# A change to a kernel

A Trainium2 kernel in raw Bass. Each change is traced through the code before it is run; then its result is given, and at the end why.

## The inputs

From the reference program:

~~~python
kernel_name = 'mk_gnn_ffn_d1_gnn_r8_944a0f'
~~~

The reference program's inputs, by name, type and shape:

~~~text
x: float32 [1250, 512]
src: int32 [40000]
dst: int32 [40000]
L0_gnn_W1: float32 [512, 256]
L0_gnn_b1: float32 [256]
L0_gnn_W2: float32 [256, 512]
L0_gnn_b2: float32 [512]
L0_ffn_W_gate: float32 [512, 8]
L0_ffn_b_gate: float32 [8]
L0_ffn_W_thr: float32 [512, 1]
L0_ffn_b_thr: float32 [1]
L0_ffn_W_exp: float32 [8, 512, 512]
L0_ffn_b_exp: float32 [8, 512]
~~~

## The kernel

This version passes the check below. Parts that the changes do not touch are left out, as marked.

~~~python
from contextlib import ExitStack
import concourse.bass as bass
from concourse import mybir
ALU = mybir.AluOpType
ACT = mybir.ActivationFunctionType
AX_X = mybir.AxisListType.X
F32 = mybir.dt.float32
F16 = mybir.dt.float16
I32 = mybir.dt.int32
I16 = mybir.dt.int16
ds = bass.ds
LN_EPS = 1e-5
MAX_THRESHOLD = 0.25
WSCALE = 64.0
def gnn_moe(nc, x, src, dst, W1, b1, W2, b2, Wg, bg, Wt, bt, We, be, out):
    N, D = x.shape
    C = W1.shape[1]
    NE = src.shape[0]
    EXP = We.shape[0]
    TILES = 10
    R = N // TILES
    KD = D // 128
    KC = C // 128
    EP = 125
    GJ = 4
    ROWS = NE // (EP * GJ)
    CH = ROWS * GJ
    WIN = 12
    HI = 10
    LO = 125
    SW = HI * LO
    POS = WIN * HI
    SEG = 126
    SEGS = 2
    HOT = SEGS * SEG
    REC = 2 * SEGS
    SHIFT = 128 - SEG
    NG = 54
    NV = 2 * NG
    CAP = 6
    RINGS = 5
    LAG = 5
    SUM_LAG = 7
    FIXED = ((1, 2, (6, 6)), (2, 1, (4, 4)))
    LOOP = ((1, (5, 5), 0), (2, (4, 4), 0), (3, (6,), 11), (4, (5,), 9), (5, (4,), 7), (10, (6,), 5), (13, (5,), 4),
            (30, (4,), 3), (NG - 1, (3,), 2), (NG, (2,), 0))
    FRONT = max(behind for g, parts, behind in LOOP)
    PADS = max(n * sum(parts) for g, n, parts in FIXED) + 2 * max(sum(parts) + behind for g, parts, behind in LOOP)
    CHUNKS = FRONT + CH + PADS
    WORD = 4096
    ROUND = 12582912.0
    G1 = EXP + 1
    BANK = 512
    assert R * TILES == N and SW == N and CH * EP == NE and LO == R and POS <= SEG and LO <= SEG
# ... lines 55 to 57 left out
    with ExitStack() as ctx:
        def sb(name, shape, dt=F32):
            return ctx.enter_context(nc.sbuf_tensor(name, shape, dt))
        def sem(name):
            return ctx.enter_context(nc.semaphore(name))
        ps_g = ctx.enter_context(nc.psum_tensor("ps_g", [128, 5 * BANK], F32))
        ps_w = [ctx.enter_context(nc.psum_tensor(f"ps_w{i}", [128, BANK], F32)) for i in range(2)]
        ps_a = ctx.enter_context(nc.psum_tensor("ps_a", [128, BANK], F32))
        g_view = ps_g[:, 0:KC * SW].rearrange("p (c s) -> p c s", c=KC)
        RING = 4
# ... lines 68 to 71 left out
        YS = len(ps_y)
        ps_first = ps_exp + [ps_w[0][0:R, :], ps_a[0:R, :], ps_w[1][0:R, :]]
        FIRST_AT = (0, 1, 2, 3, 4, 5, 6, 0, 1, 4)
        FILL_AT = TILES - RING
        PAIRS = TILES // 2
        UNITS = PAIRS * (EXP - 1)
        H = D // 2
        ps_y4 = [ps_g[:, 4 * BANK:5 * BANK], ps_g[:, 3 * BANK:4 * BANK], ps_a[:, :], ps_w[1][:, :]]
        ps_x3 = [ps_g[:, 2 * BANK:3 * BANK], ps_g[:, 0:BANK], ps_g[:, BANK:2 * BANK]]
        Y_AFTER = (1, 4, 6, 7)
        X_AFTER = (3, 8, 9)
        ps_spare = ps_w[0]
        BLOCKS = 7
# ... lines 85 to 89 left out
        TABLE = (NV - 4) * POS + SEG
        PIECE = 700
        PIECES = -(-TABLE // PIECE)
        PIECES_AHEAD = 5
# ... lines 94 to 103 left out
        ones = sb("ones", [128, 128])
# ... lines 105 to 108 left out
        b1_all = sb("b1_all", [R, C])
        b1_col = sb("b1_col", [128, KC])
        b1_wide = sb("b1_wide", [128, KC, R])
# ... lines 112 to 139 left out
        HOTS = 8
# ... lines 141 to 147 left out
        XTS = 4
# ... lines 149 to 152 left out
        counts = [sb(f"counts{i}", [128, 2 * LO]) for i in range(RINGS)]
        late = sb("late", [128, 4 * SW])
        a_t = [late[0:R, i * SW:(i + 1) * SW] for i in range(3)]
# ... lines 156 to 162 left out
        KB = 3 * EXP
# ... lines 164 to 170 left out
        W_GROUPS = ((0, 4), (4, 8), (8, TILES))
# ... lines 172 to 174 left out
        S_SLOTS = 3
# ... lines 176 to 207 left out
        w1_in, b1_in, w2_in, b2_in = sem("w1_in"), sem("b1_in"), sem("w2_in"), sem("b2_in")
# ... lines 209 to 220 left out
        r_scaled, b1_ready, b2_done, b2_ready = sem("r_scaled"), sem("b1_ready"), sem("b2_done"), sem("b2_ready")
# ... lines 222 to 225 left out
        win_done, win_out = sem("win_done"), sem("win_out")
        win_moved = [sem(f"win_moved{q}") for q in range(RINGS)]
        a_summed = sem("a_summed")
        g_done = sem("g_done")
# ... lines 230 to 245 left out
        mask_ready, be_hi_done, be_ready, bias_zeroed = sem("mask_ready"), sem("be_hi_done"), sem("be_ready"), sem("bias_zeroed")
        w_hi_done, w_3_ready, w_turned, w_t_ready, bias_done = (sem("w_hi_done"), sem("w_3_ready"), sem("w_turned"),
                                                                sem("w_t_ready"), sem("bias_done"))
        ln1_warm = sem("ln1_warm")
        CONSTS = 9
        SLOTS = TILES
        NORM_AT = {0: 2, 1: 4, 2: 5, 3: 6, 4: 7}
        RSTD_AT = {1: 0, 3: 1, 5: 2, 6: 3, 7: 4}
        MOMENTS_AHEAD = 4
        LAST_SLOT = {2: 0, 4: 1, 5: 2, 6: 3, 7: 4, 8: 5, 9: 6}
        turn_bank = [ps_g[:, (3 + k) * BANK:(4 + k) * BANK] for k in range(2)]
        r_bank = [ps_g[0:R, (1 + k) * BANK:(1 + k) * BANK + C] for k in range(2)]
        mean_bank = ps_g[:, 2 * BANK:2 * BANK + C]
        G_PARTS = ((0, 1), (1, 5), (5, TILES))
        SUMS_AT = {9: 0, 10: 1, 11: 2}
        tokens = [slice(i * R, (i + 1) * R) for i in range(TILES)]
        def windows_of(g):
            return (2 * g,) if g in (0, 1, NG - 1) else (2 * g, 2 * g + 1)
        def row_of(v):
            return WIN * (v // 2) if v < 4 else WIN * (v - 2)
        def fixed_of(g):
            return next(((n, tuple((0, m) for m in parts)) for end, n, parts in FIXED if g < end), (0, ()))
        def loop_of(g):
            parts = next(parts for end, parts, behind in LOOP if g < end)
            return tuple((s, m) for s in range(len(windows_of(g))) for m in parts)
        def size_of(parts):
            return sum(m for s, m in parts if s == 0)
        def stage_of(g):
            return g + sum(n for end, n, parts in FIXED if end <= g)
        def hot_at(stage, p):
            return 2 * (stage % 4) + p
        def group_rows(fill, *rows):
            a = 0
            for end, parts, behind in LOOP:
                n, ahead = sum(parts), fixed_of(a)[0] * size_of(fixed_of(a)[1])
                value_of = {"add_a": (n - 1) / 2.0 - CH - ahead, "add_b": (n - 1) / 2.0 - CH - ahead - behind, "first_b": float(behind),
                            "inv": 1.0 / n, "size": float(n * REC * WORD), "base": float((FRONT + CH + ahead) * REC * (WORD + 1))}
                for row, name in rows:
                    fill(row, value_of[name], a, end)
                a = end
        def behind_of(g):
            return next(behind for end, parts, behind in LOOP if g < end)
        def table_part(g):
            return -(-(row_of(windows_of(g)[-1]) * HI + SEG) // PIECE)
        MOVES, MOVED, MOVED_BY, LAST = [], [], {}, {}
# ... lines 291 to 299 left out
            MOVES.append(moves)
            total[g % RINGS] += 16 * len(moves)
            MOVED.append(total[g % RINGS])
            for s, a, z, tile, at in moves:
                LAST[tile] = g
                MOVED_BY[tile] = list(total)
        def moved(eng, tile):
            for q in range(RINGS):
                eng.wait_ge(win_moved[q], MOVED_BY[tile][q])
        PRODUCT, READ = {}, {}
        for t in range(UNITS + 1):
            for name, u in (("P1", t), ("P7", t - 1), ("P2", t), ("P3", t - 1), ("P6", t), ("P4", t - 1), ("P5", t)):
                if 0 <= u < UNITS:
# ... lines 313 to 316 left out
        def expert_of(u):
            return 1 + u // PAIRS
        block = ctx.enter_context(nc.Block())
        @block.sync
        def _(sp):
            sp.dma_start(dst_i[:, :, :], dst.rearrange("(g j e) -> g j e", j=GJ, e=EP)).then_inc(dst_in, 16)
            sp.dma_start(src_i[:, :, :], src.rearrange("(g j e) -> g j e", j=GJ, e=EP)).then_inc(src_in, 16)
            for j in range(TILES // 2):
                if j == 1:
                    sp.dma_start(w1_sb[:, :, :], W1.rearrange("(k p) c -> p k c", p=128)).then_inc(w1_in, 16)
                sp.dma_start(x_sb[0:112, 2 * j:2 * j + 2, :],
                             x[2 * j * R:(2 * j + 2) * R, :].rearrange("(t p) d -> p t d", p=R)[0:112, :, :]).then_inc(x_in[j], 16)
            sp.dma_start(b1_all[:, :], b1.partition_broadcast(R)).then_inc(b1_in, 16)
            sp.dma_start(b1_col[:, :], b1.rearrange("(c p) -> p c", p=128), allow_slow_non_contiguous=True).then_inc(b1_in, 16)
            def load_expert(e):
                sp.dma_start(stage[e % 2][:, :].rearrange("p (k f) -> p k f", k=KD),
                             We[e, :, :].rearrange("(k p) f -> p k f", p=128)).then_inc(we_in[e % 2], 16)
            sp.dma_start(w2_sb[:, :, :], W2.rearrange("(k p) c -> p k c", p=128)).then_inc(w2_in, 16)
            sp.dma_start(b2_sb[:, :], b2.partition_broadcast(R)).then_inc(b2_in, 16)
            sp.dma_start(wg_sb[:, :, 0:EXP], Wg.rearrange("(k p) c -> p k c", p=128)).then_inc(wg_in, 16)
            sp.dma_start(wg_sb[:, :, EXP:G1], Wt.rearrange("(k p) c -> p k c", p=128),
                         allow_slow_non_contiguous=True).then_inc(wg_in, 16)
            sp.dma_start(bg_sb[:, 0:EXP], bg.partition_broadcast(R)).then_inc(bg_in, 16)
            sp.dma_start(bg_sb[:, EXP:G1], bt.partition_broadcast(R)).then_inc(bg_in, 16)
            load_expert(0)
            load_expert(1)
            begun = 2
            for g in range(NG):
                q = g % RINGS
                sp.wait_ge(win_out, g + 1)
                for s, a, z, tile, at in MOVES[g]:
                    if tile > begun:
                        begun = tile
                        sp.wait_ge(g_done, tile - 2)
                        sp.wait_ge(a_summed, max(tile - 3, 1))
                    sp.dma_start(a_t[tile % 3][at:at + z - a, :].rearrange("p (h l) -> p h l", h=HI),
                                 counts[q][SHIFT + a * HI:SHIFT + z * HI, s * LO:(s + 1) * LO]).then_inc(win_moved[q], 16)
            sp.wait_ge(we_lo_done, 1)
            load_expert(2)
            sp.wait_ge(y_done, TILES)
            for r in range(3):
                sp.dma_start(be_in3[r * EXP:(r + 1) * EXP, :], be[:, :]).then_inc(be_in, 16)
            for e in range(3, EXP):
                sp.wait_ge(wb_lo_done, BLOCKS * (e - 2))
                load_expert(e)
            for u in range(UNITS - PAIRS, UNITS):
                for name, i in (("P3", 2 * (u % PAIRS)), ("P4", 2 * (u % PAIRS) + 1)):
                    sp.wait_ge(acc_step, READ[name, u])
                    sp.dma_start(out[i * R:i * R + 112, :], x_sb[0:112, i, :]).then_inc(out_sent, 16)
            sp.wait_ge(out_sent, 32 * TILES)
        @block.gpsimd
        def _(pool):
            nc.gpsimd.memset(ident[:, :], 0.0).then_inc(const_base, 1)
            nc.gpsimd.memset(ones[:, :], 1.0).then_inc(const_ready, 1)
            nc.gpsimd.memset(eps[:, :], LN_EPS).then_inc(const_ready, 1)
            nc.gpsimd.iota(base_row[:, 0:4], pattern=[[WIN, 2], [2 * N, 2]], base=0, channel_multiplier=0,
# ... lines 373 to 392 left out
            def fill(row, value, a, z):
                nc.gpsimd.memset(row[:, a:z], value).then_inc(rows_ready, 1)
# ... lines 395 to 402 left out
            def block_sums(e):
                w = stage[e % 2][:, :].rearrange("p (k f) -> p k f", k=KD)
                b11, b12, b21, b22 = w[:, 0:2, 0:H], w[:, 0:2, H:D], w[:, 2:4, 0:H], w[:, 2:4, H:D]
                pool.wait_ge(we_in[e % 2], 16 * (e // 2 + 1))
                pool.wait_ge(wb_lo_done, BLOCKS * (e - 1))
                nc.gpsimd.tensor_tensor(t_sum[:, T1 - T1, :, :], b12, b11, ALU.subtract).then_inc(t_added, 1)
                nc.gpsimd.tensor_tensor(t_sum[:, T3 - T1, :, :], b22, b12, ALU.subtract).then_inc(t_added, 1)
                pool.wait_ge(t_added, 4 * (e - 1) + 1)
                nc.gpsimd.tensor_tensor(t_sum[:, T2 - T1, :, :], b22, t_sum[:, T1 - T1, :, :], ALU.subtract).then_inc(t_added, 1)
                pool.wait_ge(t_added, 4 * (e - 1) + 3)
                nc.gpsimd.tensor_tensor(t_sum[:, T4 - T1, :, :], b21, t_sum[:, T2 - T1, :, :], ALU.subtract).then_inc(t_added, 1)
# ... lines 414 to 440 left out
        def _(act):
            def load_rest(k, a, z):
                act.dma_start(x_sb[112:R, a:z, :], x.rearrange("(t p) d -> p t d", p=R)[112:R, a:z, :]).then_inc(x_rest[k], 16)
            act.wait_ge(const_ready, 2)
            nc.scalar.activation(std1[:, 0:1], eps[0:R, :], ACT.Sqrt).then_inc(ln1_warm, 1)
            def moments(i):
                act.wait_ge(x_in[i // 2], 16)
                act.wait_ge(x_rest[min(i // 2, 1)], 16)
                nc.scalar.activation(moment_out[:, :], x_sb[:, i, :], ACT.Copy, scale=-1.0 / D,
                                     accum_out=minus_mean1[:, i:i + 1]).then_inc(ln1_mean, 1)
                act.wait_ge(ln1_mean, i + 1)
                nc.scalar.activation(moment_out[:, :], x_sb[:, i, :], ACT.Square, bias=minus_mean1[:, i:i + 1], scale=1.0,
                                     accum_out=squares1[:, i:i + 1]).then_inc(ln1_squares, 1)
                act.wait_ge(ln1_squares, i + 1)
                nc.scalar.activation(std1[:, i:i + 1], squares1[:, i:i + 1], ACT.Sqrt, bias=eps[0:R, :], scale=1.0 / D).then_inc(ln1_std, 1)
            def turned(i):
                act.wait_ge(x_turned, i + 1)
                if i >= XTS:
                    act.wait_ge(r_done, i - XTS + 1)
                nc.scalar.activation(x_t[i % XTS][:, :, :], turn_bank[i % 2].rearrange("p (k t) -> p k t", k=KD)[:, :, 0:R],
                                     ACT.Copy).then_inc(x_t_ready, 1)
            def rectified(i):
                act.wait_ge(r_done, i + 1)
                act.wait_ge(ln1_rstd, i // 2 + 1)
                nc.scalar.activation(r_sb[:, i, :], r_bank[i % 2], ACT.Copy, scale=rstd1[:, i:i + 1]).then_inc(r_scaled, 1)
            def block_out(g):
                q = g % RINGS
                if g >= RINGS:
                    act.wait_ge(win_moved[q], MOVED[g - RINGS])
                act.wait_ge(win_done, g + 1)
                cols = LO * len(windows_of(g))
                nc.scalar.activation(counts[q][:, 0:cols], ps_w[g % 2][:, 0:cols], ACT.Copy).then_inc(win_out, 1)
            def table(k):
                a, z = k * PIECE, min((k + 1) * PIECE, TABLE)
                nc.scalar.activation(places_all[:, a:z], places_all[:, 0:z - a], ACT.Identity, bias=piece_base[:, k:k + 1],
                                     scale=1.0).then_inc(places_ready, 1)
            load_rest(0, 0, 2)
            load_rest(1, 2, TILES)
            act.wait_ge(places_ready, 2)
            for k in range(1, 1 + PIECES_AHEAD):
                table(k)
            act.wait_ge(self_base, 2)
            act.wait_ge(const_ready, CONSTS)
            for a in (0, WIN):
                at = LO if a == 0 else 2 * LO + WIN
                nc.scalar.activation(self_lo[0:2 * WIN, at:at + WIN], ident[0:2 * WIN, a:a + WIN], ACT.Copy).then_inc(self_ready, 1)
            key_view = keys[:, FRONT * REC:(FRONT + CH) * REC].rearrange("p (c t) -> p c t", t=REC)
            act.wait_ge(keys_turned, 1)
            nc.scalar.activation(key_view[:, :, 0:2], ps_w[0][0:EP, 0:CH].unsqueeze(2).broadcast_to([EP, CH, 2]),
                                 ACT.Copy).then_inc(keys_placed, 1)
            act.wait_ge(keys_turned, 2)
            nc.scalar.activation(key_view[:, :, 2:REC], ps_w[1][0:EP, 0:CH].unsqueeze(2).broadcast_to([EP, CH, 2]),
                                 ACT.Copy).then_inc(keys_placed, 1)
            turned(0)
            turned(1)
            for i in range(MOMENTS_AHEAD):
                moments(i)
            turned(2)
            turned(3)
            for k in range(SLOTS):
                if k + MOMENTS_AHEAD < TILES:
                    moments(k + MOMENTS_AHEAD)
                if k > 0:
                    rectified(k - 1)
                if k + XTS < TILES:
                    turned(k + XTS)
                if k in LAST_SLOT:
                    block_out(LAST_SLOT[k])
            rectified(TILES - 1)
            act.wait_ge(b1_in, 32)
            nc.scalar.activation(b1_all[:, :], b1_all[:, :], ACT.Copy, scale=-1.0).then_inc(b1_ready, 1)
            for c in range(KC):
                nc.scalar.activation(b1_wide[:, c, :], ones[:, 0:R], ACT.Copy, scale=b1_col[:, c:c + 1]).then_inc(b1_ready, 1)
            def high_blocks(e, n):
                w = stage[e % 2][:, :].rearrange("p (k f) -> p k f", k=KD)
                hi = wb_hi[e % 2]
                if n == 0:
                    act.wait_ge(we_in[e % 2], 16 * (e // 2 + 1))
                    if e == 2:
                        act.wait_ge(exp_done, TILES)
                    if e > 2:
                        act.wait_ge(product_done, PRODUCT["P4", PAIRS * (e - 2) - 1])
                    nc.scalar.activation(hi[:, B11, :, :], w[:, 0:2, 0:H], ACT.Copy, scale=WSCALE).then_inc(wb_hi_done, 1)
                if n == 1:
                    nc.scalar.activation(hi[:, B21:B22 + 1, :, :].rearrange("p q k f -> p k q f"),
                                         w[:, 2:4, :].rearrange("p k (q f) -> p k q f", q=2), ACT.Copy, scale=WSCALE).then_inc(wb_hi_done, 1)
                if n == 2:
                    act.wait_ge(t_added, 4 * e)
                    nc.scalar.activation(hi[:, T1:T4 + 1, :, :], t_sum[:, :, :, :], ACT.Copy, scale=WSCALE).then_inc(wb_hi_done, 1)
            for g in range(max(LAST_SLOT.values()) + 1, NG):
                block_out(g)
                if PIECES_AHEAD + g - max(LAST_SLOT.values()) < PIECES:
                    table(PIECES_AHEAD + g - max(LAST_SLOT.values()))
                if g in (38, 40, 42):
                    high_blocks(1, (g - 38) // 2)
                if g == 33:
                    act.wait_ge(we_in[0], 16)
                    nc.scalar.activation(we_hi, stage[0][:, :], ACT.Copy, scale=WSCALE).then_inc(we_hi_done, 1)
                if g == 35:
                    act.wait_ge(wg_in, 32)
                    nc.scalar.activation(wg_2[:, :, 0:G1], wg_sb[:, :, :], ACT.Copy, scale=WSCALE).then_inc(wg_hi_done, 1)
            act.wait_ge(g_done, TILES)
            for a, z in G_PARTS:
                nc.scalar.activation(g_sb[:, :, a * R:z * R], g_view[:, :, a * R:z * R], ACT.Copy).then_inc(g_out, 1)
            def deviation(i):
                act.wait_ge(ln2_mv, i + 1)
                nc.scalar.activation(std2[:, i:i + 1], mv2[:, i, 1:2], ACT.Sqrt, bias=eps[0:R, :], scale=1.0).then_inc(ln2_std, 1)
            def norm(i):
                act.wait_ge(ln2_shift, i + 1)
                if i >= 2:
                    act.wait_ge(xn2_turned, i - 1)
                nc.scalar.activation(xn[i % 2][:, :], x_sb[:, i, :], ACT.Identity, bias=shift2[:, i:i + 1],
                                     scale=rstd2[:, i:i + 1]).then_inc(xn2_ready, 1)
            def turn(i):
                act.wait_ge(xn2_turned, i + 1)
                turned_x = ps_t[i % 2][:, :].rearrange("p (k t) -> p k t", k=KD)[:, :, 0:R]
                nc.scalar.activation(xt[:, :, tokens[i]], turned_x, ACT.Copy).then_inc(xt_ready, 1)
                nc.scalar.activation(xhi[:, :, tokens[i]], turned_x, ACT.Copy).then_inc(xhi_ready, 1)
            def high_sums(j):
                act.wait_ge(s_pads, 1 + S_SLOTS)
                act.wait_ge(s_added, 4 * (j + 1))
                nc.scalar.activation(s_hi[:, j, :, :, :], s_sum[j % S_SLOTS], ACT.Copy).then_inc(s_hi_done, 1)
# ... lines 563 to 597 left out
        def _(dve):
            def fill(row, value, a, z):
                nc.vector.memset(row[:, a:z], value).then_inc(rows_ready, 1)
# ... lines 601 to 661 left out
            def rstd(j):
                dve.wait_ge(ln1_std, 2 * j + 2)
                nc.vector.reciprocal(rstd1[:, 2 * j:2 * j + 2], std1[:, 2 * j:2 * j + 2]).then_inc(ln1_rstd, 1)
            def centre():
                dve.wait_ge(w1_mean, 1)
                nc.vector.scalar_tensor_tensor(out=w1_sb[:, :, :], in0=mean_bank.unsqueeze(1).broadcast_to([128, KD, C]),
                                               scalar=-1.0 / D, in1=w1_sb[:, :, :], op0=ALU.mult, op1=ALU.add).then_inc(w1_ready, 1)
            def first_norm(n):
                if n == 0:
                    centre()
                if n in RSTD_AT:
                    rstd(RSTD_AT[n])
            def places_of(v, n):
                base = places_all[0:EP, 0:SEG]
                return bass.AP(base.tensor, base.offset, [list(base.ap[0]), [0, n], [row_of(v) * HI, SEGS], [2, SEG // 2], [1, 2]])
            def compare(g):
                word = dve.snap(word_reg)
                dve.wait_ge(places_ready, 1 + table_part(g))
                if g == 0:
                    dve.wait_ge(pads_ready, 2)
                windows = windows_of(g)
                def one_step(stage, parts, k, ahead):
                    for p, (s, n) in enumerate(parts):
                        key_at = nc.s_assert_within(
                            k + (s * behind_of(g) + sum(m for r, m in parts[:p] if r == s) - ahead) * REC, 0, (CHUNKS - n) * REC,
                            skip_runtime_bounds_check_because="the table's steps begin at or behind a group's first chunk, the pads hold the rest")
                        if p == 0:
                            dve.wait_ge(hot_used, dve.snap(need_reg))
                        nc.vector.tensor_tensor(hot[hot_at(stage, p)][:, 0:n, :].rearrange("p c (k x j) -> p c k x j", k=SEGS, j=2),
                                                places_of(windows[s], n),
                                                keys[:, ds(key_at, n * REC)].rearrange("p (c k j) -> p c k j", k=SEGS, j=2).unsqueeze(3)
                                                .broadcast_to([EP, n, SEGS, SEG // 2, 2]),
                                                ALU.is_equal).then_inc(hot_ready[p], 1)
                def step_done():
                    dve.reg_add(turn_reg, turn_reg, 1)
                    dve.reg_add(need_reg, turn_reg, 1)
                stage = stage_of(g)
                steps, parts = fixed_of(g)
                for f in range(steps, 0, -1):
                    dve.reg_add(need_reg, end_reg[stage % 4], 1)
                    one_step(stage, parts, word % WORD, f * size_of(parts))
                    step_done()
                    dve.reg_mov(end_reg[stage % 4], turn_reg)
                    stage = stage + 1
                    first_norm(NORM_AT[g] - f)
                parts = loop_of(g)
                step = size_of(parts) * REC
                dve.reg_add(need_reg, end_reg[stage % 4], 1)
                with dve.Fori(word % WORD, word // WORD, step) as k:
                    one_step(stage, parts, k, 0)
                    if g + 1 < NG:
                        dve.reg_load(word_reg, wtab[0:1, g + 1:g + 2])
                    step_done()
                dve.reg_mov(end_reg[stage % 4], turn_reg)
            def column_sum(i):
                moved(dve, i)
                if i > 1:
                    dve.wait_ge(a_summed, i - 1)
                nc.vector.tensor_tensor(a_sum, a_t[0] if i == 1 else a_sum, a_t[i % 3], ALU.add).then_inc(a_summed, 1)
            def block_sum(q):
                w = stage[1][:, :].rearrange("p (k f) -> p k f", k=KD)
                b11, b12, b21, b22 = w[:, 0:2, 0:H], w[:, 0:2, H:D], w[:, 2:4, 0:H], w[:, 2:4, H:D]
                if q == T1:
                    dve.wait_ge(we_in[1], 16)
                    nc.vector.tensor_tensor(t_sum[:, T1 - T1, :, :], b12, b11, ALU.subtract).then_inc(t_added, 1)
                if q == T3:
                    nc.vector.tensor_tensor(t_sum[:, T3 - T1, :, :], b22, b12, ALU.subtract).then_inc(t_added, 1)
                if q == T2:
                    dve.wait_ge(t_added, 1)
                    nc.vector.tensor_tensor(t_sum[:, T2 - T1, :, :], b22, t_sum[:, T1 - T1, :, :], ALU.subtract).then_inc(t_added, 1)
                if q == T4:
                    dve.wait_ge(t_added, 3)
                    nc.vector.tensor_tensor(t_sum[:, T4 - T1, :, :], b21, t_sum[:, T2 - T1, :, :], ALU.subtract).then_inc(t_added, 1)
            def raise_to_bias(half):
                a, z = half * TILES // 2, (half + 1) * TILES // 2
                dve.wait_ge(b1_ready, 1 + KC)
                dve.wait_ge(r_scaled, TILES)
                nc.vector.tensor_tensor(r_sb[:, a:z, :], r_sb[:, a:z, :], b1_all[:, :].unsqueeze(1).broadcast_to([R, z - a, C]),
                                        ALU.max).then_inc(r_ready, 1)
            RAISE_AT = {10: 0, 13: 1}
            SUM_AT = {5: T1, 6: T3, 7: T2, 8: T4}
            COLUMNS_AT = {LAST[i] + SUM_LAG: i for i in range(1, TILES - 2)}
            for g in range(NG):
                compare(g)
                if g in NORM_AT:
                    first_norm(NORM_AT[g])
                if g in SUM_AT:
                    block_sum(SUM_AT[g])
                if g in RAISE_AT:
                    raise_to_bias(RAISE_AT[g])
                if g in COLUMNS_AT:
                    column_sum(COLUMNS_AT[g])
# ... lines 754 to 760 left out
            def low_block(e, q):
                w = stage[e % 2][:, :].rearrange("p (k f) -> p k f", k=KD)
                of = {B11: w[:, 0:2, 0:H], B21: w[:, 2:4, 0:H], B22: w[:, 2:4, H:D]}
                dve.wait_ge(wb_hi_done, 3 * (e - 1) + (1 if q == B11 else 2 if q <= B22 else 3))
                nc.vector.scalar_tensor_tensor(out=wb_lo[e % 2][:, q, :, :], in0=of[q] if q <= B22 else t_sum[:, q - T1, :, :],
                                               scalar=WSCALE, in1=wb_hi[e % 2][:, q, :, :],
                                               op0=ALU.mult, op1=ALU.subtract).then_inc(wb_lo_done, 1)
# ... lines 768 to 807 left out
            def low_sums(j):
                dve.wait_ge(s_hi_done, j + 1)
                nc.vector.tensor_tensor(s_lo[:, j, :, :, :], s_sum[j % S_SLOTS], s_hi[:, j, :, :, :],
                                        ALU.subtract).then_inc(s_lo_done, 1)
            s = [0]
            def step(ins):
                ins.then_inc(gate_step, 1)
                s[0] = s[0] + 1
                dve.wait_ge(gate_step, s[0])
            def per_tile(col):
                return col[:, :].unsqueeze(2).broadcast_to([R, TILES, EXP])
# ... lines 819 to 850 left out
            def add_first(i):
                dve.wait_ge(exp_done, i + 1)
                nc.vector.scalar_tensor_tensor(out=x_sb[:, i, :], in0=ps_first[FIRST_AT[i]], scalar=weight_s[:, 0, i:i + 1],
                                               in1=x_sb[:, i, :], op0=ALU.mult, op1=ALU.add).then_inc(acc_step, 1)
            def add_bias(i):
                dve.wait_ge(bias_done, i + 1)
                nc.vector.tensor_tensor(x_sb[:, i, :], ps_spare[0:R, :], x_sb[:, i, :], ALU.add).then_inc(bias_added, 1)
            def add_product(name, u, bank, i, a, z, at):
                dve.wait_ge(product_done, PRODUCT[name, u])
                dve.wait_ge(acc_step, READ[name, u] - 2)
                nc.vector.scalar_tensor_tensor(out=x_sb[:, i, a:z], in0=bank[0:R, at:at + z - a],
                                               scalar=weight_s[:, expert_of(u), i:i + 1], in1=x_sb[:, i, a:z],
                                               op0=ALU.mult, op1=ALU.add).then_inc(acc_step, 1)
# ... lines 864 to 918 left out
        def _(pe):
# ... lines 920 to 932 left out
            def turn_x(i):
                if i % 2 == 0:
                    pe.wait_ge(x_in[i // 2], 16)
                if i in (0, 2):
                    pe.wait_ge(x_rest[i // 2], 16)
                if i >= 2:
                    pe.wait_ge(x_t_ready, i - 1)
                for k in range(KD):
                    t = nc.tensor.transpose(turn_bank[i % 2][:, k * 128:k * 128 + R], x_sb[:, i, k * 128:(k + 1) * 128], ident[0:R, 0:R])
                t.then_inc(x_turned, 1)
# ... lines 943 to 955 left out
            def hidden(i):
                if i == 0:
                    pe.wait_ge(w1_ready, 1)
                if i >= 2:
                    pe.wait_ge(r_scaled, i - 1)
                pe.wait_ge(x_t_ready, i + 1)
                for k in range(KD):
                    z = nc.tensor.matmul(r_bank[i % 2], x_t[i % XTS][:, k, :], w1_sb[:, k, :], start=(k == 0), stop=(k == KD - 1))
                z.then_inc(r_done, 1)
            cuts = [(c, max(c * SW, k * BANK), min((c + 1) * SW, (k + 1) * BANK))
                    for c in range(KC) for k in range(5) if max(c * SW, k * BANK) < min((c + 1) * SW, (k + 1) * BANK)]
            def aggregate(i, first, last, closes=None):
                if first == 0:
                    moved(pe, i)
                    if i == 0:
                        pe.wait_ge(r_scaled, TILES)
                    pe.wait_ge(r_ready, 1 if i < TILES // 2 else 2)
                for n, (c, a, z) in enumerate(cuts[first:last]):
                    opens = i == 0 and (first + n == 0 or a // BANK != cuts[first + n - 1][1] // BANK)
                    g = nc.tensor.matmul(ps_g[:, a:z], r_sb[:, i, c * 128:(c + 1) * 128], a_t[i % 3][:, a - c * SW:z - c * SW],
                                         start=opens, stop=False, skip_group_check=True)
                    if n == 0 and closes is not None:
                        g.then_inc(win_done, 1)
                if last == len(cuts):
                    g.then_inc(g_done, 1)
            turn_reg = pe.alloc_register("pe_turn")
            pe.reg_mov(turn_reg, 1)
            slot = [0]
            def next_slot():
                k = slot[0]
                if k == 0:
                    turn_x(2)
                    turn_x(3)
                if k < SLOTS:
                    hidden(k)
                    if k + XTS < TILES:
                        turn_x(k + XTS)
                slot[0] = k + 1
            def self_entries(g):
                bank = ps_w[g % 2]
                cols = LO * len(windows_of(g))
                row = row_of(2 * g)
                tile, at = row // R, row % R
                last = min(row + WIN * len(windows_of(g)), N)
                whole = last <= (tile + 1) * R
                rows = 128 if whole else (tile + 1) * R - row
                nc.tensor.matmul(bank[:, 0:cols], self_pos[0:rows, HI - 1 - tile:HI - 1 - tile + 128],
                                 self_lo[0:rows, LO - at:LO - at + cols], start=True, stop=False, skip_group_check=True)
                if not whole:
                    a = 0 if rows <= WIN else LO
                    nc.tensor.matmul(bank[:, a:cols], self_pos[:, HI - 2 - tile:HI - 2 - tile + 128],
                                     self_lo[:, 2 * LO - at + a:2 * LO - at + cols], start=False, stop=False, skip_group_check=True)
            def count(g):
                bank = ps_w[g % 2]
                if g >= 2:
                    pe.wait_ge(win_out, g - 1)
                self_entries(g)
                def one_step(stage, parts):
                    turn = pe.snap(turn_reg)
                    for p, (s, n) in enumerate(parts):
                        one_hots = hot[hot_at(stage, p)]
                        pe.wait_ge(hot_ready[p], turn)
                        for c in range(n):
                            mm = nc.tensor.matmul(bank[:, s * LO:(s + 1) * LO], one_hots[:, c, HOT - 128:HOT], one_hots[:, c, 0:LO],
                                                  start=False, stop=False, skip_group_check=True)
                    mm.then_inc(hot_used, 1)
                    pe.reg_add(turn_reg, turn_reg, 1)
                stage = stage_of(g)
                steps, parts = fixed_of(g)
                for f in range(steps):
                    one_step(stage, parts)
                    stage = stage + 1
                    next_slot()
                with pe.Fori(0, pe.value_load(wtab[0:1, NG + g:NG + g + 1])):
                    one_step(stage, loop_of(g))
            pe.wait_ge(self_ready, 4)
            begins = [LAST[i] + LAG for i in range(TILES)]
            pieces = {}
            for i in range(TILES - 1):
                for n in range(len(cuts)):
                    pieces.setdefault(begins[i] + min(n, 4), []).append((i, n))
            for g in range(NG):
                count(g)
                if g not in pieces:
                    nc.tensor.matmul(ps_w[g % 2][:, 0:2], zeros[0:1, 0:128], zeros[0:1, 0:2], start=False, stop=True,
                                     skip_group_check=True).then_inc(win_done, 1)
                    next_slot()
                else:
                    i, n = pieces[g][0]
                    aggregate(i, n, n + len(pieces[g]), closes=g)
            for g in sorted(pieces):
                if g >= NG:
                    aggregate(TILES - 2, pieces[g][0][1], pieces[g][-1][1] + 1)
            aggregate(TILES - 1, 0, 2)
            pe.wait_ge(w2_in, 16)
            pe.wait_ge(b1_ready, 1 + KC)
            pe.wait_ge(win_out, NG)
            for c in range(KC):
                b = nc.tensor.matmul(ps_w[1][0:R, :], b1_wide[:, c, :], w2_sb[:, c, :], start=(c == 0), stop=(c == KC - 1))
            b.then_inc(b2_done, 1)
            pe.wait_ge(a_summed, TILES - 1)
            for i in range(TILES):
                dg = nc.tensor.matmul(ps_a[0:R, i:i + 1], a_sum[:, i * R:(i + 1) * R], ones[0:R, 0:1], start=True, stop=True)
            dg.then_inc(deg_done, 1)
            aggregate(TILES - 1, 2, len(cuts))
            def y_tile(i):
                pe.wait_ge(g_out, 1 + sum(i >= z for a, z in G_PARTS))
                if i >= YS:
                    pe.wait_ge(x1_ready, i - YS + 1)
                elif i >= 1:
                    pe.wait_ge(g_out, len(G_PARTS))
                for c in range(KC):
                    y = nc.tensor.matmul(ps_y[i % YS], g_sb[:, c, tokens[i]], w2_sb[:, c, :], start=(c == 0), stop=(c == KC - 1))
                y.then_inc(y_done, 1)
            def turn(i):
                pe.wait_ge(xn2_ready, i + 1)
                if i == 1:
                    pe.wait_ge(b2_ready, 1)
                if i > 1:
                    pe.wait_ge(xhi_ready, i - 1)
                if i == 0:
                    pe.wait_ge(deg_ready, 1)
                for k in range(KD):
                    t = nc.tensor.transpose(ps_t[i % 2][:, k * 128:k * 128 + R], xn[i % 2][:, k * 128:(k + 1) * 128], ident[0:R, 0:R])
                t.then_inc(xn2_turned, 1)
            def gate(i):
                pe.wait_ge(xlo_ready, i + 1)
                if i == 0:
                    pe.wait_ge(wg_lo_done, 1)
                    pe.wait_ge(g_out, len(G_PARTS))
                for k in range(KD):
                    nc.tensor.matmul(ps_gate[:, i, :], xhi[:, k, tokens[i]], wg_2[:, k, :], start=(k == 0), stop=False,
                                     skip_group_check=True)
                for k in range(KD):
                    gt = nc.tensor.matmul(ps_gate[:, i, 0:G1], xlo[:, k, tokens[i]], wg_2[:, k, 0:G1], start=False,
                                          stop=(k == KD - 1), skip_group_check=True)
                gt.then_inc(gate_done, 1)
# ... lines 1093 to 1124 left out
            def tile_of(i, k):
                at = k * N + i * R
                return split[:, at:at + 128], split[:, KD * N + at:KD * N + at + 128]
            def sum_of(j, c, k):
                return s_hi[:, j, c, k, :], s_lo[:, j, c, k, :]
            def product(u, halves, q, out_cols, opens):
                par = expert_of(u) % 2
                for k, (hi_x, lo_x) in enumerate(halves):
                    nc.tensor.matmul(out_cols, hi_x, wb_hi[par][:, q, k, :], start=(opens and k == 0), stop=False, skip_group_check=True)
                    nc.tensor.matmul(out_cols, hi_x, wb_lo[par][:, q, k, :], start=False, stop=False, skip_group_check=True)
                    mm = nc.tensor.matmul(out_cols, lo_x, wb_hi[par][:, q, k, :], start=False, stop=(k == 1), skip_group_check=True)
                mm.then_inc(product_done, 1)
            def turn_weights(g):
                a, z = W_GROUPS[g]
                if g == 0:
                    pe.wait_ge(w_3_ready, 2)
                    pe.wait_ge(acc_step, TILES)
                else:
                    pe.wait_ge(w_t_ready, g)
                for i in range(a, z):
                    t = nc.tensor.transpose(ps_spare[0:KB, (i - a) * R:(i - a + 1) * R], w_3[:, i, :], ident[0:R, 0:R])
                t.then_inc(w_turned, 1)
            def bias_tile(i):
                if i == 0:
                    pe.wait_ge(w_t_ready, len(W_GROUPS))
                    pe.wait_ge(be_ready, 1)
                else:
                    pe.wait_ge(bias_added, i)
                nc.tensor.matmul(ps_spare[0:R, :], w_t[:, tokens[i]], be_3[:, :], start=True, stop=True).then_inc(bias_done, 1)
# ... lines 1154 to 1192 left out
_INS = ['x', 'src', 'dst', 'L0_gnn_W1', 'L0_gnn_b1', 'L0_gnn_W2', 'L0_gnn_b2', 'L0_ffn_W_gate', 'L0_ffn_b_gate',
        'L0_ffn_W_thr', 'L0_ffn_b_thr', 'L0_ffn_W_exp', 'L0_ffn_b_exp']
_OUTS = [((1250, 512), 'float32')]
def kernel(**inputs):
# ... lines 1197 to 1202 left out
    for name in _INS:
        a = _np.ascontiguousarray(inputs[name])
        arrays[f"in_{name}_dram"] = a
        args.append(nc.dram_tensor(f"in_{name}_dram", a.shape, _mybir.dt.from_np(a.dtype), kind="ExternalInput").ap())
    for i, (shape, dtype) in enumerate(_OUTS):
        dt = _mybir.dt.from_np(_np.dtype(dtype))
        args.append(nc.dram_tensor(f"out_{i}_dram", shape, dt, kind="ExternalOutput").ap())
# ... lines 1210 to 1214 left out
~~~

## The check

Each version is built for the chip and then run in the instruction-level simulator with its race detector on. The run must end, and the outputs must be finite and agree with the reference within bounds. A version can fail by a data race, a semaphore race, a deadlock, NaN or inf, wrong values, a read of memory that it has not written, or a refusal by the build. The simulator fills memory that was never written with NaN and refuses most reads of bytes that still belong to an earlier tile.

## Change 1, to the kernel above

~~~diff
--- before.py
+++ after.py
@@ -41,11 +41,11 @@
     RINGS = 5
     LAG = 5
     SUM_LAG = 7
-    FIXED = ((1, 2, (6, 6)), (2, 1, (4, 4)))
+    FIXED = ((1, 2, (6, 6)), (2, 1, (4, 4)), (3, 1, (6,)), (4, 1, (5,)), (5, 1, (4,)))
     LOOP = ((1, (5, 5), 0), (2, (4, 4), 0), (3, (6,), 11), (4, (5,), 9), (5, (4,), 7), (10, (6,), 5), (13, (5,), 4),
             (30, (4,), 3), (NG - 1, (3,), 2), (NG, (2,), 0))
     FRONT = max(behind for g, parts, behind in LOOP)
-    PADS = max(n * sum(parts) for g, n, parts in FIXED) + 2 * max(sum(parts) + behind for g, parts, behind in LOOP)
+    PADS = max(n * sum(parts) for end, n, parts in FIXED) + 2 * max(sum(parts) + behind for g, parts, behind in LOOP)
     CHUNKS = FRONT + CH + PADS
     WORD = 4096
     ROUND = 12582912.0
@@ -249,10 +249,11 @@
         ln1_warm = sem("ln1_warm")
         CONSTS = 9
         SLOTS = TILES
-        NORM_AT = {0: 2, 1: 4, 2: 5, 3: 6, 4: 7}
-        RSTD_AT = {1: 0, 3: 1, 5: 2, 6: 3, 7: 4}
+        SLOT_STEPS = 2
+        SLOTTED = 13
+        RSTD_AT = {1: 0, 4: 1, 8: 2, 12: 3, 16: 4}
         MOMENTS_AHEAD = 4
-        LAST_SLOT = {2: 0, 4: 1, 5: 2, 6: 3, 7: 4, 8: 5, 9: 6}
+        ACT_MOVES = 14
         turn_bank = [ps_g[:, (3 + k) * BANK:(4 + k) * BANK] for k in range(2)]
         r_bank = [ps_g[0:R, (1 + k) * BANK:(1 + k) * BANK + C] for k in range(2)]
         mean_bank = ps_g[:, 2 * BANK:2 * BANK + C]
@@ -264,7 +265,8 @@
         def row_of(v):
             return WIN * (v // 2) if v < 4 else WIN * (v - 2)
         def fixed_of(g):
-            return next(((n, tuple((0, m) for m in parts)) for end, n, parts in FIXED if g < end), (0, ()))
+            n, parts = next(((n, parts) for end, n, parts in FIXED if g < end), (0, ()))
+            return n, tuple((s, m) for s in range(len(windows_of(g))) for m in parts)
         def loop_of(g):
             parts = next(parts for end, parts, behind in LOOP if g < end)
             return tuple((s, m) for s in range(len(windows_of(g))) for m in parts)
@@ -272,6 +274,8 @@
             return sum(m for s, m in parts if s == 0)
         def stage_of(g):
             return g + sum(n for end, n, parts in FIXED if end <= g)
+        def last_step_of(g):
+            return g + sum(n for end, n, parts in FIXED if end <= g + 1)
         def hot_at(stage, p):
             return 2 * (stage % 4) + p
         def group_rows(fill, *rows):
@@ -303,6 +307,16 @@
             for s, a, z, tile, at in moves:
                 LAST[tile] = g
                 MOVED_BY[tile] = list(total)
+        def move(eng, g, strip, begun):
+            q = g % RINGS
+            for s, a, z, tile, at in MOVES[g]:
+                if s == strip:
+                    if tile > begun[0]:
+                        begun[0] = tile
+                        eng.wait_ge(g_done, tile - 2)
+                        eng.wait_ge(a_summed, max(tile - 3, 1))
+                    eng.dma_start(a_t[tile % 3][at:at + z - a, :].rearrange("p (h l) -> p h l", h=HI),
+                                  counts[q][SHIFT + a * HI:SHIFT + z * HI, s * LO:(s + 1) * LO]).then_inc(win_moved[q], 16)
         def moved(eng, tile):
             for q in range(RINGS):
                 eng.wait_ge(win_moved[q], MOVED_BY[tile][q])
@@ -340,17 +354,12 @@
             sp.dma_start(bg_sb[:, EXP:G1], bt.partition_broadcast(R)).then_inc(bg_in, 16)
             load_expert(0)
             load_expert(1)
-            begun = 2
+            begun = [2]
             for g in range(NG):
-                q = g % RINGS
                 sp.wait_ge(win_out, g + 1)
-                for s, a, z, tile, at in MOVES[g]:
-                    if tile > begun:
-                        begun = tile
-                        sp.wait_ge(g_done, tile - 2)
-                        sp.wait_ge(a_summed, max(tile - 3, 1))
-                    sp.dma_start(a_t[tile % 3][at:at + z - a, :].rearrange("p (h l) -> p h l", h=HI),
-                                 counts[q][SHIFT + a * HI:SHIFT + z * HI, s * LO:(s + 1) * LO]).then_inc(win_moved[q], 16)
+                move(sp, g, 0, begun)
+                if g < ACT_MOVES:
+                    move(sp, g, 1, begun)
             sp.wait_ge(we_lo_done, 1)
             load_expert(2)
             sp.wait_ge(y_done, TILES)
@@ -474,6 +483,11 @@
                 a, z = k * PIECE, min((k + 1) * PIECE, TABLE)
                 nc.scalar.activation(places_all[:, a:z], places_all[:, 0:z - a], ACT.Identity, bias=piece_base[:, k:k + 1],
                                      scale=1.0).then_inc(places_ready, 1)
+            def bias_sides():
+                act.wait_ge(b1_in, 32)
+                nc.scalar.activation(b1_all[:, :], b1_all[:, :], ACT.Copy, scale=-1.0).then_inc(b1_ready, 1)
+                for c in range(KC):
+                    nc.scalar.activation(b1_wide[:, c, :], ones[:, 0:R], ACT.Copy, scale=b1_col[:, c:c + 1]).then_inc(b1_ready, 1)
             load_rest(0, 0, 2)
             load_rest(1, 2, TILES)
             act.wait_ge(places_ready, 2)
@@ -497,20 +511,22 @@
                 moments(i)
             turned(2)
             turned(3)
+            ended = {last_step_of(g): g for g in range(SLOTTED)}
             for k in range(SLOTS):
                 if k + MOMENTS_AHEAD < TILES:
                     moments(k + MOMENTS_AHEAD)
+                else:
+                    table(1 + PIECES_AHEAD + k + MOMENTS_AHEAD - TILES)
+                if k == 6:
+                    bias_sides()
                 if k > 0:
                     rectified(k - 1)
-                if k + XTS < TILES:
-                    turned(k + XTS)
-                if k in LAST_SLOT:
-                    block_out(LAST_SLOT[k])
+                for step in range(SLOT_STEPS * k, SLOT_STEPS * (k + 1)):
+                    if step in ended:
+                        block_out(ended[step])
+                    if step == SLOT_STEPS * k and k + XTS < TILES:
+                        turned(k + XTS)
             rectified(TILES - 1)
-            act.wait_ge(b1_in, 32)
-            nc.scalar.activation(b1_all[:, :], b1_all[:, :], ACT.Copy, scale=-1.0).then_inc(b1_ready, 1)
-            for c in range(KC):
-                nc.scalar.activation(b1_wide[:, c, :], ones[:, 0:R], ACT.Copy, scale=b1_col[:, c:c + 1]).then_inc(b1_ready, 1)
             def high_blocks(e, n):
                 w = stage[e % 2][:, :].rearrange("p (k f) -> p k f", k=KD)
                 hi = wb_hi[e % 2]
@@ -527,10 +543,15 @@
                 if n == 2:
                     act.wait_ge(t_added, 4 * e)
                     nc.scalar.activation(hi[:, T1:T4 + 1, :, :], t_sum[:, :, :, :], ACT.Copy, scale=WSCALE).then_inc(wb_hi_done, 1)
-            for g in range(max(LAST_SLOT.values()) + 1, NG):
+            begun = [2]
+            first_out = 1 + max(g for g in range(SLOTTED) if last_step_of(g) < SLOT_STEPS * SLOTS)
+            for g in range(first_out, NG):
                 block_out(g)
-                if PIECES_AHEAD + g - max(LAST_SLOT.values()) < PIECES:
-                    table(PIECES_AHEAD + g - max(LAST_SLOT.values()))
+                if g >= ACT_MOVES:
+                    act.wait_ge(win_out, g + 1)
+                    move(act, g, 1, begun)
+                if 1 + PIECES_AHEAD + MOMENTS_AHEAD + g - first_out < PIECES:
+                    table(1 + PIECES_AHEAD + MOMENTS_AHEAD + g - first_out)
                 if g in (38, 40, 42):
                     high_blocks(1, (g - 38) // 2)
                 if g == 33:
@@ -703,7 +724,7 @@
                     step_done()
                     dve.reg_mov(end_reg[stage % 4], turn_reg)
                     stage = stage + 1
-                    first_norm(NORM_AT[g] - f)
+                    first_norm(last_step_of(g) - f)
                 parts = loop_of(g)
                 step = size_of(parts) * REC
                 dve.reg_add(need_reg, end_reg[stage % 4], 1)
@@ -735,16 +756,15 @@
             def raise_to_bias(half):
                 a, z = half * TILES // 2, (half + 1) * TILES // 2
                 dve.wait_ge(b1_ready, 1 + KC)
-                dve.wait_ge(r_scaled, TILES)
+                dve.wait_ge(r_scaled, z)
                 nc.vector.tensor_tensor(r_sb[:, a:z, :], r_sb[:, a:z, :], b1_all[:, :].unsqueeze(1).broadcast_to([R, z - a, C]),
                                         ALU.max).then_inc(r_ready, 1)
-            RAISE_AT = {10: 0, 13: 1}
+            RAISE_AT = {11: 0, 17: 1}
             SUM_AT = {5: T1, 6: T3, 7: T2, 8: T4}
             COLUMNS_AT = {LAST[i] + SUM_LAG: i for i in range(1, TILES - 2)}
             for g in range(NG):
                 compare(g)
-                if g in NORM_AT:
-                    first_norm(NORM_AT[g])
+                first_norm(last_step_of(g))
                 if g in SUM_AT:
                     block_sum(SUM_AT[g])
                 if g in RAISE_AT:
@@ -980,17 +1000,15 @@
                     g.then_inc(g_done, 1)
             turn_reg = pe.alloc_register("pe_turn")
             pe.reg_mov(turn_reg, 1)
-            slot = [0]
-            def next_slot():
-                k = slot[0]
-                if k == 0:
-                    turn_x(2)
-                    turn_x(3)
-                if k < SLOTS:
+            def slot_behind(step):
+                k = step // SLOT_STEPS
+                if k * SLOT_STEPS == step and k < SLOTS:
+                    if k == 0:
+                        turn_x(2)
+                        turn_x(3)
                     hidden(k)
                     if k + XTS < TILES:
                         turn_x(k + XTS)
-                slot[0] = k + 1
             def self_entries(g):
                 bank = ps_w[g % 2]
                 cols = LO * len(windows_of(g))
@@ -1025,21 +1043,26 @@
                 for f in range(steps):
                     one_step(stage, parts)
                     stage = stage + 1
-                    next_slot()
+                    slot_behind(last_step_of(g) - steps + f)
                 with pe.Fori(0, pe.value_load(wtab[0:1, NG + g:NG + g + 1])):
                     one_step(stage, loop_of(g))
             pe.wait_ge(self_ready, 4)
-            begins = [LAST[i] + LAG for i in range(TILES)]
             pieces = {}
             for i in range(TILES - 1):
                 for n in range(len(cuts)):
-                    pieces.setdefault(begins[i] + min(n, 4), []).append((i, n))
+                    g = LAST[i] + LAG + min(n, 4)
+                    if i == 0:
+                        g = SLOTTED + n // 3
+                    if i == 1:
+                        g = SLOTTED + 2 + n // 2
+                    pieces.setdefault(g, []).append((i, n))
+            assert last_step_of(SLOTTED - 1) >= SLOT_STEPS * (SLOTS - 1)
             for g in range(NG):
                 count(g)
                 if g not in pieces:
                     nc.tensor.matmul(ps_w[g % 2][:, 0:2], zeros[0:1, 0:128], zeros[0:1, 0:2], start=False, stop=True,
                                      skip_group_check=True).then_inc(win_done, 1)
-                    next_slot()
+                    slot_behind(last_step_of(g))
                 else:
                     i, n = pieces[g][0]
                     aggregate(i, n, n + len(pieces[g]), closes=g)
~~~

### Trace

1. Diff inventory, in order.
- `FIXED` gains one unrolled step for g=2, 3, 4; the `PADS` hunk renames a variable.
- `NORM_AT` and `LAST_SLOT` go; `SLOT_STEPS`, `SLOTTED`, `ACT_MOVES` come; `RSTD_AT` is re-timed.
- `fixed_of` now yields both strips; `last_step_of` and `move` are new.
- SP moves strip 0, plus strip 1 for g<14. ACT moves strip 1 from g=14 (`counts`, `a_t`, `win_moved`).
- ACT: `bias_sides` at slot 6, re-spread `table`, `block_out`, `turned`.
- DVE: `first_norm` every group; `raise_to_bias` waits `r_scaled` z, at g=11 and 17.
- PE: `slot_behind`; pieces of tiles 0 and 1 moved.

2. Step numbers. `last_step_of`: g=0→2, 1→4, 2→6, 3→8, 4→10, 5→11, then g+6, so 12→18. PE calls `slot_behind` with 0, 1, 2 for g=0, then 3, 4, then 5, 6, up to 18. Every even step 0..18 occurs once, giving `hidden(0..9)`. At g=13..17 the piece branch skips the call, but step 19 is odd and 20 onward has k≥10. The assert needs 18 >= 18 and holds. DVE's `last_step_of(g) - f` gives 0 and 1 for g=0, so `centre()` and all five `rstd` run once.

3. Do the fixed steps address properly? For g=2, parts are ((0,6),(1,6)) and `size_of` is 6. `group_rows` takes `fixed_of(a)` per `LOOP` segment; segments 0-1, 1-2, 2-3, 3-4, 4-5 and 5-10 each have a single fixed setting, so `base` and `add_a` shift by 6, 5, 4 for the right groups. The fixed key is k - 6*REC plus the strip's `behind`. Hot tiles: `2 * (stage % 4) + p`, p≤1, n≤6=CAP. Both engines use `stage_of`, so slots agree. `PADS` is 24+34, unchanged, and covers 6+11.

4. `reg_load(word_reg...)` sits inside the loop, so each group needs one loop trip. Could the extra fixed step leave zero? The step count's arithmetic and any clamp are left out. The printed constants subtract `ahead` the same way as for g=0, 1, and a span near `behind`+1 (12, 10, 8) exceeds 6, 5, 4. This stays a residual doubt.

5. ACT slots against PE and DVE, by hand.
- Slot 0: moments(4), no block_out, turned(4). PE issues turn_x(4) at step 0 after hidden(0), which needs w1_ready from DVE step 0.
- Slot 1: rectified(0) needs rstd(0) at DVE step 1; step 2 is block_out(0), then turned(5) needing r_done 2. PE posts win_done, then hidden(1), turn_x(5): same order.
- Slot 5: rectified(4) needs rstd(2) at DVE step 8, which needs moments(5) of slot 1. Steps 10 and 11 are block_out(4), turned(9), block_out(5). turned(9) needs r_done 6, from hidden(5) at step 10, which needs r_scaled 4 from slot 4.
- Slot 7: rectified(6) needs rstd(3) at step 12, whose moments(7) are in slot 3.
- Slot 9: rectified(8) needs rstd(4) at step 16, moments(9) in slot 5; then block_out(12).
No cycle appears.

6. PE at g=13 waits `r_scaled` 10 and `r_ready` 1 before tile 0. rectified(9) follows block_out(12) on ACT and precedes block_out(13); hidden(9) was at step 18. raise(0) on DVE at g=11 needs only r_scaled 5 and b1_ready 3, from slot 6. It touches `r_sb[:, 0:5]`, already scaled. Closed by ACT's order.

7. PSUM reuse at g=13 and 14: `aggregate` opens banks of `ps_g` that held `r_bank` and `turn_bank`. r_scaled 10 ends the first reads, and hidden(9)'s x_t_ready 10 ends the second. With KC=2 there are six cuts at 0, 512, 1024, 1250, 1536, 2048. The split after three gives cut 3 in bank 2 `opens` false, since cut 2 opened it: its bits are clear, so it overwrites, as the Trainium skill states on its PSUM page.

8. Pieces: LAST is 6, 11, 16, 21, 27, 32, 37, 42, 47 for tiles 0..8. Tile 0 lands at 13-14, tile 1 at 15-17, tile 2 at 21-25, tile 3 at 26-30, tile 4 at 32-36. No group holds two tiles, which `pieces[g][0]` requires.

9. Two queues on one `win_moved[q]`: can a later move fill an earlier count? The Trainium skill's DMA page warns that transfers sharing a semaphore do so. Group g+5's moves follow win_out g+6, whose block_out first waited `MOVED[g]`, covering both queues' increments. Only one group per ring is in flight, and every wait is a group total. `moved` uses such totals as well.

10. DMA reading `counts`: ACT waits `win_out` g+1 before its own move, so completion, not issue, orders it. The overwrite of `counts[q]` waits MOVED.

11. `a_t` reuse from ACT. Its `begun` starts at 2; at g=14 rows 312-335 are tile 2. Tile 3 first appears at g=16, window row 372, strip 1. ACT then waits `g_done` 1 (PE g=14) and `a_summed` 1. column_sum(1) comes on DVE after compare(18). Does stopping ACT after block_out(16) block it? win_out is 17, so PE may run count(17) (needs 16) and count(18) (needs 17). compare(18) is stage 24 and waits on stage 20, group 14. It needs pieces 0..6, and tables through 12 are done by then. column_sum(1) needs groups up to 11 only. raise(1) at g=17 needs r_scaled 10, long met. ACT resumes.

12. Later tiles: tile 4 at g=21 needs g_done 2 (PE 17); tile 5 at 27 needs 3 (25) and a_summed 2 (23); tile 6 at 32 needs 4 (30) and 3 (28); tile 7 at 37 needs 36 and 34; tile 8 at 42 needs 41 and 39; tile 9 at 47 needs 46 and 44. All lie behind. SP keeps its own `begun` and performs the same waits.

13. Tables: 12606/700 gives 19 pieces. 1..5 first, 6..9 in slots 6..9, then 10+g-13 up to 18 at g=21. Each once, ahead of `table_part`; compare(21) needs piece 7. `first_out` is 13.

14. Legality: a DMA issued from ACT is hardware-generated and takes SBUF to SBUF. `bias_sides` keeps its b1_in wait, and `ones` was awaited through const_ready.

15. Weighing. The riskiest access is ACT's strip-1 move into `a_t[0]` at g=16; `eng.wait_ge(g_done, tile - 2)` and `eng.wait_ge(a_summed, max(tile - 3, 1))` close the race, and win_out 17 keeps PE running to group 18. The unseen trip-count arithmetic remains. The forecast is a pass.

Verdict before the run: it passes the check (chance of passing: 79 in 100).

### Result

The version passed the check. It also gave the right result on a Trainium2 chip.

## Why change 1 passed

A near version deadlocked:

~~~text
DeadlockException: Deadlock detected!
simulate(): machine quiescent with 38 timeline(s) still parked — deadlock:
  core 0 I-107: parked on SemWait { wait: SyncWait { sync_type: semaphore, id: 153, ant_name: Some("win_out"), wait_mode: sem_ge_imm, wait_value: Some(13), wait_reg: None }, receive_overhead_ns: 0 }
  core 0 I-1627: parked on SemWait { wait: SyncWait { sync_type: semaphore, id: 142, ant_name: Some("b1_ready"), wait_mode: sem_ge_imm, wait_value: Some(3), wait_reg: None }, receive_overhead_ns: 11 }
[cut]
~~~

From that version to this one:

~~~diff
--- before.py
+++ after.py
@@ -484,4 +484,9 @@
                 nc.scalar.activation(places_all[:, a:z], places_all[:, 0:z - a], ACT.Identity, bias=piece_base[:, k:k + 1],
                                      scale=1.0).then_inc(places_ready, 1)
+            def bias_sides():
+                act.wait_ge(b1_in, 32)
+                nc.scalar.activation(b1_all[:, :], b1_all[:, :], ACT.Copy, scale=-1.0).then_inc(b1_ready, 1)
+                for c in range(KC):
+                    nc.scalar.activation(b1_wide[:, c, :], ones[:, 0:R], ACT.Copy, scale=b1_col[:, c:c + 1]).then_inc(b1_ready, 1)
             load_rest(0, 0, 2)
             load_rest(1, 2, TILES)
@@ -513,4 +518,6 @@
                 else:
                     table(1 + PIECES_AHEAD + k + MOMENTS_AHEAD - TILES)
+                if k == 6:
+                    bias_sides()
                 if k > 0:
                     rectified(k - 1)
@@ -521,8 +528,4 @@
                         turned(k + XTS)
             rectified(TILES - 1)
-            act.wait_ge(b1_in, 32)
-            nc.scalar.activation(b1_all[:, :], b1_all[:, :], ACT.Copy, scale=-1.0).then_inc(b1_ready, 1)
-            for c in range(KC):
-                nc.scalar.activation(b1_wide[:, c, :], ones[:, 0:R], ACT.Copy, scale=b1_col[:, c:c + 1]).then_inc(b1_ready, 1)
             def high_blocks(e, n):
                 w = stage[e % 2][:, :].rearrange("p (k f) -> p k f", k=KD)
~~~

The likeliest break was the new slot loop, which runs block_out up to group 12, against the raise at g=11. After compare(11), VectorE waits `dve.wait_ge(b1_ready, 1 + KC)`, which is 3. ScalarE's slot 9 holds block_out(12), because `last_step_of(12)` is 18, and block_out(12) waits for win_done 13. TensorE posts that only after count(12), which needs one-hots from compare(12), and VectorE issues compare(12) only after the raise.

The near version ran the b1 activations after the slot loop, behind block_out(12). ScalarE then waited for group 12, group 12 for VectorE, and VectorE for b1_ready. The message fits. I-1627, parked on `b1_ready` 3, is likely VectorE's raise. I-107, parked on `win_out` 13, is likely the sync queue at g=12, since ScalarE never issued block_out(12).

Here `if k == 6: bias_sides()` places the three increments before slot 6's rectified(5) and block_out(6). They need only b1_in 32, from loads the sync queue issues before its group loop. The other wait, `dve.wait_ge(r_scaled, z)`, needs 5, and rectified(4) is in slot 5.

The deciding rule comes from the code: each engine's program order together with its waits. In the kernel before the change, the raise came at g=10, while the last slot block was 6 and the bias work followed directly after `rectified(TILES - 1)`, so no wait on group 12 preceded it.

The trace in hindsight. The forecast was right. Step 6 decided it with "needs only r_scaled 5 and b1_ready 3, from slot 6"; it did not spell out that the same work placed after block_out(12) closes a cycle, and step 15 named the strip-1 move as the riskiest place instead. Step 4 rested on left-out trip-count lines and a guess at the span; the pass shows that the extra fixed steps gave right values for the tested inputs, and the loop's `reg_load` doubt did not materialise there.

To carry over. When a wait is moved earlier or blocking work is added ahead of its producer on an in-order engine, list every wait that stands before the increment there and check that none depends on work the waiter issues later.
